# A change to a kernel

A Trainium2 kernel in Tile. Each change is traced through the code before it is run; then its result is given, and at the end why.

## The inputs

From the reference program:

~~~python
kernel_name = 'mk_gnn_ffn_d4_gnn_r16_bab3b4'
~~~

The reference program's inputs, by name, type and shape:

~~~text
x: float32 [625, 512]
src: int32 [20000]
dst: int32 [20000]
edge_attr_4: float32 [20000, 4]
edge_attr_8: float32 [20000, 8]
L0_gnn_W1: float32 [512, 512]
L0_gnn_b1: float32 [512]
L0_gnn_W2: float32 [512, 512]
L0_gnn_b2: float32 [512]
L0_ffn_Ws: float32 [512, 8]
L0_ffn_bs: float32 [8]
L0_ffn_W1: float32 [8, 512, 128]
L0_ffn_b1: float32 [8, 128]
L0_ffn_W2: float32 [8, 128, 512]
L0_ffn_b2: float32 [8, 512]
L1_gnn_W_up0: float32 [128, 128]
L1_gnn_W_up1: float32 [128, 128]
L1_gnn_W_mlp1: float32 [8, 64]
L1_gnn_W_mlp2: float32 [64, 64]
L1_gnn_W_mlp3: float32 [64, 64]
L1_gnn_W_mlp4: float32 [64, 512]
L1_gnn_W_out0: float32 [256, 128]
L1_gnn_W_out1: float32 [256, 128]
L1_ffn_W1: float32 [128, 512]
L1_ffn_b1: float32 [128]
L1_ffn_W2: float32 [128, 128]
L1_ffn_b2: float32 [128]
L1_ffn_W3: float32 [512, 128]
L1_ffn_b3: float32 [512]
L2_gnn_W: float32 [512, 1024]
L2_gnn_b: float32 [512]
L2_ffn_W_ih: float32 [4, 2048, 512]
L2_ffn_W_hh: float32 [4, 2048, 512]
L2_ffn_b_ih: float32 [4, 2048]
L2_ffn_b_hh: float32 [4, 2048]
L2_ffn_W_sel: float32 [4, 1536]
L2_ffn_b_sel: float32 [4]
L3_gnn_W_l: float32 [512, 512]
L3_gnn_b_l: float32 [512]
L3_gnn_W_r: float32 [512, 512]
L3_gnn_gamma: float32 [512]
L3_gnn_beta: float32 [512]
L3_ffn_w_q: float32 [512, 512]
L3_ffn_keys: float32 [8, 256, 2, 32]
L3_ffn_weight_down_embed: float32 [4096, 512]
L3_ffn_weight_up_embed: float32 [4096, 512]
~~~

## The kernel

This version passes the check below. Parts that the changes do not touch are left out, as marked.

~~~python
import math
from contextlib import ExitStack
import concourse.bass as bass
import concourse.tile as tile
from concourse import mybir
from concourse.bass import ds
from concourse.masks import make_identity
from concourse._compat import with_exitstack
F32 = mybir.dt.float32
BF16 = mybir.dt.bfloat16
F16 = mybir.dt.float16
I32 = mybir.dt.int32
# ... lines 13 to 19 left out
DVE = mybir.EngineType.DVE
# ... lines 21 to 27 left out
EG = 4
# ... lines 29 to 34 left out
def kernel_body(ctx: ExitStack, tc: tile.TileContext, a: dict, out: bass.AP):
# ... lines 36 to 91 left out
    with tc.tile_pool(name="ab1", bufs=1) as ab1:
# ... lines 93 to 117 left out
        with tc.tile_pool(name="abw", bufs=2) as abw, \
                tc.tile_pool(name="abps0", bufs=1, space=PSUM) as psum:
# ... lines 120 to 154 left out
        with tc.tile_pool(name="ab", bufs=1) as ab, \
                tc.tile_pool(name="abps", bufs=1, space=PSUM) as abps:
# ... lines 157 to 169 left out
            with tc.tile_critical(), ExitStack() as sems:
                te, ac, ve = nc.tensor, nc.scalar, nc.vector
                p2d, d2p, p2e, e2p, p2a, a2p = (
                    sems.enter_context(nc.semaphore(f"ab_{n}"))
                    for n in ("p2d", "d2p", "p2e", "e2p", "p2a", "a2p"))
                def take(engine, sem, n):
                    engine.wait_ge(sem, n).then_inc(sem, -n)
# ... lines 177 to 188 left out
                ve.sem_inc(p2d, EG)
                for i in range(NT):
                    name, only, cur, end = loop(ve, "d", i)
                    nc.br(name, engines=only)
                    with nc.body(name, valid_engines=only):
                        j = ve.snap(cur, min_val=0, max_val=EJ - EG)
                        for v in range(EG):
                            ve.tensor_scalar(hd[v], nodes[:, tok(i)], dst_f[:, ds(j + v, 1)], None,
                                             ALU.is_equal).wait_op(p2d, v + 1, "sem-ge")
# ... lines 198 to 207 left out
                def layers(ends):
                    for k in ends:
                        out_ = (h1, h2, h3w[:, ds(ac.snap(o3, min_val=0, max_val=LAST), 2 * P)])[k]
                        ac.activation(out_, hid[k], AF.Silu, scale=s2 if k else s1).wait_op(
                            p2a, 3 - k, "sem-ge").then_inc(a2p, 1)
# ... lines 213 to 216 left out
                ac.sem_inc(a2p, 3)
                ac.sem_inc(e2p, 2)
# ... lines 219 to 234 left out
                def layer(k):
                    rhs = (ea8[:, ds(te.snap(at, min_val=0, max_val=LAST), 2 * P)], h1, h2)[k]
                    te.matmul(hid[k], (wm1, wm2, wm3)[k], rhs, start=True, stop=True).wait_op(
                        a2p, 2 if k == 2 else 3, "sem-ge").then_inc(p2a, 1)
# ... lines 239 to 241 left out
                for i in range(NT):
# ... lines 243 to 247 left out
                    with nc.body(name, valid_engines=only):
                        for v in range(EG):
                            for k, part in enumerate(parts):
                                mm = te.matmul(acc[i % 2][k][:, 0:part.stop - part.start], hd[v],
                                               hs[v][:, part], start=False, stop=False)
                                if k == 0:
                                    mm.wait_op(d2p, v + 1, "sem-ge")
                            mm.then_inc(p2d, 1)
# ... lines 256 to 269 left out
        with tc.tile_pool(name="abps2", bufs=2, space=PSUM) as psum:
# ... lines 271 to 278 left out
    with tc.tile_pool(name="w0", bufs=1) as w0:
# ... lines 280 to 299 left out
        with tc.tile_pool(name="l0", bufs=1) as l0, tc.tile_pool(name="l0w", bufs=2) as l0w, \
                tc.tile_pool(name="l0ps", bufs=2, space=PSUM) as psum:
# ... lines 302 to 378 left out
    with tc.tile_pool(name="l1", bufs=1) as l1:
# ... lines 380 to 394 left out
        with tc.tile_pool(name="l1u", bufs=1) as l1u, tc.tile_pool(name="l1uw", bufs=2) as l1uw, \
                tc.tile_pool(name="l1ups", bufs=2, space=PSUM) as psum:
# ... lines 397 to 413 left out
        with tc.tile_pool(name="ed", bufs=1) as ed, \
                tc.tile_pool(name="eacc", bufs=1, space=PSUM) as eacc:
# ... lines 416 to 429 left out
            with tc.tile_critical(), ExitStack() as sems:
                te, ac, ve, gp = nc.tensor, nc.scalar, nc.vector, nc.gpsimd
                TURN = (0, 2, 1, 3)
                h3w = h3T.rearrange("p g e -> p (g e)")
                def semaphore(name):
                    return sems.enter_context(nc.semaphore(f"l1_{name}"))
                def take(engine, sem, n):
                    engine.wait_ge(sem, n).then_inc(sem, -n)
                p2d_t, p2d_s, p2a, p2e, e2p, a2p, a2p_h, d2a, d2p, d2d, d2g, g2g, g2d_arm = (semaphore(n) for n in (
                    "p2d_t", "p2d_s", "p2a", "p2e", "e2p", "a2p", "a2p_h", "d2a", "d2p", "d2d", "d2g", "g2g", "g2d_arm"))
                g2d = [semaphore(f"g2d{v}") for v in range(EG)]
# ... lines 441 to 447 left out
                ve.sem_inc(d2g, EG)
                for v in range(EG):
                    gp.inc_swdge_sem([g2d[v]], [16], mode="add")
                for i in range(NT):
                    name, only, cur, end = loop(gp, "g", i)
                    nc.br(name, engines=only)
                    with nc.body(name, valid_engines=only):
                        j = gp.snap(cur, min_val=0, max_val=EJ - EG)
                        for v in range(EG):
                            gp.tensor_copy(who[:, v:v + 1], src_i[:, ds(j + TURN[v], 1)]).wait_op(
                                d2g, v + 1, "sem-ge").then_inc(g2g, 1)
                            take(gp, g2g, 1)
                            gp.inc_swdge_sem([g2d[v]], [16], mode="sub")
                            gp.sem_inc(g2d_arm, 1)
                            gp.indirect_dma_start(
                                out=se[v].rearrange("p m v -> p (m v)"), out_offset=None, in_=up,
                                in_offset=bass.IndirectOffsetOnAxis(ap=who[:, v:v + 1],
                                                                    axis=0)).then_inc(g2d[v], 16)
# ... lines 466 to 469 left out
                for i in range(NT):
                    name, only, cur, end = loop(ve, "d", i)
                    nc.br(name, engines=only)
                    with nc.body(name, valid_engines=only):
                        j = ve.snap(cur, min_val=0, max_val=EJ - EG)
                        for v in range(EG):
# ... lines 476 to 478 left out
                            ve.tensor_scalar(hot[b], nodes[:, tok(i)],
                                             dst_f[:, ds(j + TURN[v], 1)], None, ALU.is_equal).wait_op(p2d_s, v + 1, "sem-ge")
                            take(ve, g2d_arm, 1)
                            ve.wait_ge(g2d[v], 16)
                            ve.tensor_scalar(d1, se[v][:, 1, :], y[1], None, ALU.mult).then_inc(
                                d2d, 1)
                            ve.scalar_tensor_tensor(d2, se[v][:, 2, :], y[2], d1, ALU.mult,
                                                    ALU.add).wait_op(
                                d2d, 3 * v + 1, "sem-ge").then_inc(d2d, 1)
                            ve.tensor_tensor(
                                aw[b], tp[v][:, 0:256].rearrange("p (k v) -> p k v", k=2),
                                se[v][:, 0:1, :].to_broadcast([P, 2, 128]), ALU.mult).wait_op(
                                p2d_t, v + 1, "sem-ge").then_inc(d2a, 1)
                            ve.scalar_tensor_tensor(d3, se[v][:, 3, :], y[3], d2, ALU.mult,
                                                    ALU.add).wait_op(
                                d2d, 3 * v + 2, "sem-ge").then_inc(d2d, 1)
                            ve.scalar_tensor_tensor(
                                msg[b][1][:, 1:4, :],
                                tp[v][:, 256:384].unsqueeze(1).to_broadcast([P, 3, 128]), y[0],
                                se[v][:, 1:4, :], ALU.mult, ALU.mult).then_inc(d2g, 1)
                            ve.tensor_tensor(msg[b][1][:, 0, :], tp[v][:, 384:512], d3,
                                             ALU.mult).wait_op(
                                d2d, 3 * v + 3, "sem-ge").then_inc(d2p, 1)
# ... lines 502 to 507 left out
                cg, less_g = ac.alloc_register("l1_cols"), ac.alloc_register("l1_less")
# ... lines 509 to 514 left out
                ac.sem_inc(e2p, 2)
                for i in range(NT):
# ... lines 517 to 520 left out
                    with nc.body(name, valid_engines=only):
                        j = ac.snap(cur, min_val=0, max_val=EJ - EG)
                        for v in range(EG):
# ... lines 524 to 530 left out
                            for m in range(4):
                                last = ac.activation(msg[b][0][:, m, :], aw[b][:, min(m, 1), :],
                                                     AF.Copy, scale=ea4[:, m, ds(j + TURN[v], 1)])
                                if m == 0:
                                    last.wait_op(d2a, v + 1, "sem-ge")
                            last.then_inc(a2p, 1)
# ... lines 537 to 549 left out
                def radial(v):
# ... lines 551 to 553 left out
                    if v == 0:
                        mm.wait_op(a2p_h, 1, "sem-ge")
                    mm.then_inc(p2d_t, 1)
                def sums(i, v, n):
                    for k in range(2):
# ... lines 559 to 561 left out
                        mm.wait_op(d2p if k else a2p, n, "sem-ge").then_inc(p2d_s if k else p2a, 1)
                te.sem_inc(p2d_s, 2)
                te.sem_inc(p2a, 2)
# ... lines 565 to 603 left out
        with tc.tile_pool(name="l1ow", bufs=2) as l1ow, \
                tc.tile_pool(name="l1ops", bufs=2, space=PSUM) as psum:
# ... lines 606 to 624 left out
    with tc.tile_pool(name="w2", bufs=1) as w2:
# ... lines 626 to 628 left out
        with tc.tile_pool(name="rk", bufs=1) as rk, tc.tile_pool(name="rkw", bufs=3) as rkw:
# ... lines 630 to 651 left out
            with tc.tile_pool(name="rkps0", bufs=1, space=PSUM) as psum:
# ... lines 653 to 674 left out
            df, big = (rk.tile([128, steps], F32, name=n) for n in ("df", "big"))
            cnt = rk.tile([128, 1], F32, name="moved")
            flag = rk.tile([1, 1], I32, name="flag")
            with tc.tile_pool(name="rkps", bufs=1, space=PSUM) as psum:
# ... lines 679 to 681 left out
                with tc.tile_critical(), ExitStack() as sems:
                    te, ac, ve = nc.tensor, nc.scalar, nc.vector
                    three = [PE, mybir.EngineType.Activation, DVE]
                    class Channel:
                        def __init__(self, name, reader):
                            self.sem = sems.enter_context(nc.semaphore(name))
                            self.reader, self.n = reader, 0
                        def mark(self, ins):
                            ins.then_inc(self.sem, 1)
                            self.n += 1
                            return self, self.n
                    def after(ins, token):
                        return ins.wait_op(token[0].sem, token[1], "sem-ge") if token else ins
# ... lines 695 to 699 left out
                    a2p, p2a, p2d, d2a, a2d, d2p, d2d = channels
# ... lines 701 to 705 left out
                    with nc.body("rk_sweep", valid_engines=three):
                        ready = [None] * 3
                        for old, new in ((vs[0], vs[1]), (vs[1], vs[0])):
# ... lines 709 to 715 left out
                            for s in range(4):
# ... lines 717 to 746 left out
                                elif s == 3:
# ... lines 748 to 755 left out
                                    for ch in chunks:
# ... lines 757 to 760 left out
                                        ready[ch] = d2a.mark(wait(ve, t))
# ... lines 762 to 772 left out
                        d2p.mark(wait(ve, dd))
                        ready = d2a.mark(wait(ve, dd))
# ... lines 775 to 780 left out
            with tc.tile_pool(name="rkps2", bufs=2, space=PSUM) as psum:
# ... lines 782 to 797 left out
        with tc.tile_pool(name="l2", bufs=1) as l2, tc.tile_pool(name="l2w", bufs=2) as l2w, \
                tc.tile_pool(name="l2ps", bufs=2, space=PSUM) as psum:
# ... lines 800 to 820 left out
        with tc.tile_pool(name="gxk", bufs=1) as gxk:
            nT = gxk.tile([128, NC, N], F32, name="nT")
            with tc.tile_pool(name="gxn", bufs=1) as gxn, \
                    tc.tile_pool(name="gxps0", bufs=2, space=PSUM) as psum:
# ... lines 825 to 827 left out
            with tc.tile_pool(name="gxw", bufs=2) as gxw, \
                    tc.tile_pool(name="gxps", bufs=3, space=PSUM) as psum:
# ... lines 830 to 862 left out
        M, CH = 12, 4
        LC = (N - 1) // M
        Q0 = LC // CH // 2
        with tc.tile_pool(name="ls", bufs=1) as ls, \
                tc.tile_pool(name="lsps", bufs=1, space=PSUM) as psum:
            xr = ls.tile([128, 8 * LC], F32, name="xr")
# ... lines 869 to 871 left out
            wsel = ls.tile([128, 8, 8], F32, name="wsel")
            nc.sync.dma_start(wsel, a["L2_ffn_W_selhc"])
            ringv = ls.tile([128, 128 * M * CH + 4 * CH], F32, name="ring")
            ring = ringv[:, 0:128 * M * CH].rearrange("p (h c m r b) -> p h c m r b", h=2, c=16,
                                                      m=M, b=4)
            NS = LC // CH
            seen = ls.tile([128, NS * 8 * M], F32, name="seen")
            nc.vector.memset(seen, 1e6)
            now = ls.tile([128, 8 * M], F32, name="now")
            nc.vector.memset(now, 2e6)
            cc = ls.tile([128, 8 * M + 1], F32, name="cc")
            cs = cc[:, 1:8 * M + 1].rearrange("p (k m two) -> p k m two", k=4, two=2)[:, :, :, 0]
            ff = ls.tile([128, 8 * M], F32, name="ff")
            nc.vector.memset(ff, 0.0)
            h = ls.tile([128, 4, M], F32, name="h")
            hm = ls.tile([128, 4, 4, M], F32, name="hm")
            col = {n: ls.tile([128, w], F32, name=n) for n, w in
                   (("tig", 256), ("tf", 128), ("to", 128), ("txi", 256), ("txf", 256),
                    ("ui", 8 * M), ("uf", 8 * M), ("gig", 8 * M), ("gf", 4 * M), ("go", 4 * M),
# ... lines 891 to 898 stand in the diff
            ix_f = ls.tile([M, 1], F32, name="ix_f")
            mdv = ls.tile([M, 5 * M + 1], F32, name="md")
            md = mdv[:, 0:4 * M].rearrange("p (c m) -> p c m", m=M)
            nc.vector.memset(mdv, 0.0)
            nc.vector.tensor_copy(mdv[:, 4 * M:5 * M], ident[0:M, 0:M])
            nc.vector.tensor_copy(mdv[:, 5 * M:5 * M + 1], ident[0:M, 0:1])
            cells = ls.tile([1, 1], F32, name="cells")
            W1 = 5 * M + 1
            wj = ls.tile([1, W1], F32, name="wj")
            wtab = ls.tile([1, 4 * W1], F32, name="wtab")
            nc.vector.memset(wtab, 0.0)
# ... lines 910 to 915 left out
            wc = ls.tile([1, W1], F32, name="wc")
            nc.vector.tensor_copy(wc, wtab[:, 0:W1])
            hs = ls.tile([128, 4, M], F32, name="hs")
            tick = ls.tile([1, 1], F32, name="tick")
            nc.vector.memset(hs, 0.0)
            state = ls.tile([128, 2, 4, M], F32, name="state")
            df, dq, dr = (ls.tile([128, 8 * M], F32, name=n) for n in ("df", "dq", "dr"))
            ind = ls.tile([128, M + 1], F32, name="ind")
            nc.vector.memset(ind, 0.0)
            awake = ls.tile([128, M], F32, name="awake")
            nc.vector.memset(awake, 1.0)
            flag = ls.tile([1, 1], F32, name="flag")
            cell = ls.tile([M, 4, M], F32, name="cell")
# ... lines 929 to 931 left out
            mbv = psum.tile([128, 5 * M + 1], F32, name="mb")
            mb = mbv[:, 0:4 * M].rearrange("p (c m) -> p c m", m=M)
            up = mbv[:, 4 * M:5 * M].bitcast(I32).unsqueeze(1).to_broadcast([128, 4, M])
# ... lines 935 to 942 left out
            zero = ls.tile([1, 512], BF16, name="zero")
            nc.vector.memset(zero, 0.0)
            g0 = ls.tile([128, 4, 4], F32, name="g0")
            nc.sync.dma_start(g0, gx[:, 0:4, 0, :])
            c0, h0 = ls.tile([128, 4], F32, name="c0"), ls.tile([128, 4], F32, name="h0")
            s3 = [ls.tile([128, 4], F32, name=f"s3{i}") for i in range(3)]
            nc.scalar.activation(s3[0], g0[:, 0, :], AF.Sigmoid)
            nc.scalar.activation(s3[1], g0[:, 1, :], AF.Tanh)
            nc.vector.tensor_tensor(c0, s3[0], s3[1], ALU.mult)
            nc.scalar.activation(s3[1], c0, AF.Tanh)
            nc.scalar.activation(s3[2], g0[:, 3, :], AF.Sigmoid)
            nc.vector.tensor_tensor(h0, s3[1], s3[2], ALU.mult)
            nc.gpsimd.memset(hall, 0.0)
            nc.vector.tensor_copy(hall[:, 0, :], h0)
            nc.vector.tensor_copy(cs, c0.unsqueeze(2).to_broadcast([128, 4, M]))
            nc.vector.tensor_copy(h, h0.unsqueeze(2).to_broadcast([128, 4, M]))
            with tc.tile_critical(), ExitStack() as sems:
                def semaphore(name):
# ... lines 961 to 974 stand in the diff
                    else:
                        engine.br_ne(go_on, 0, on_true=first, on_false=end)
                te = nc.tensor
                at, left, any_r, hot_r, go_on, test = (te.alloc_register(f"ls_{n}") for n in (
                    "at", "left", "any", "hot", "go_on", "test"))
                none = 0x4B000000
                only = [PE]
                def gates(c, lhs, dst, o, w, ks, first, last):
                    mms = []
                    for k in ks:
                        for j in range(4):
# ... lines 986 to 991 left out
                te.reg_mov(at, 8 * CH * Q0)
                te.reg_mov(left, CH)
# ... lines 994 to 999 left out
                def logits(of_h):
                    if not of_h:
                        step = te.snap(at, min_val=0, max_val=8 * (LC - 1))
                        te.matmul(pl, ident[:, 0:M], xr[:, ds(step, 8)], start=True, stop=False)
                    for k in range(4):
# ... lines 1005 to 1007 left out
                        if k == 0:
                            mm.wait_op(d2p_h if of_h else a2p, 1, "sem-ge")
                    return mm
                def new_hot(engine, hot, most, test):
                    engine.reg_mov(hot, 0)
                    for c, bit in ((1, 7), (2, 11), (3, 15)):
                        engine.reg_alu(test, most, bit, ALU.logical_shift_right)
                        engine.reg_alu(test, test, 1, ALU.bitwise_and)
                        engine.reg_alu(test, test, c, ALU.mult)
                        engine.reg_add(hot, hot, test)
                def most_of(engine, most, cells_r):
                    engine.reg_alu(most, cells_r, (7 - M // 2) * 0x1111, ALU.add)
                    engine.reg_alu(most, most, 0x8888, ALU.bitwise_and)
                te.br_ne(left, 0, on_true="ls_step", on_false="ls_end")
# ... lines 1022 to 1024 left out
                with nc.body("ls_h", valid_engines=only):
                    logits(True).then_inc(p2d, 1)
# ... lines 1027 to 1031 left out
                for c in (1, 0, 2, 3):
                    with nc.body(f"ls_hot{c}", valid_engines=only):
                        gates(c, h, pig, 0, 256, (0, 1), True, False)
                        te.matmul(mbv, ones[0:M, :], mdv, start=True, stop=True).wait_op(
                            d2p_m, 1, "sem-ge").then_inc(p2d, 1)
                        gates(c, h, pig, 0, 256, (2, 3), True, True)[-1].then_inc(p2d, 1)
                        te.reg_load(any_r, cells.bitcast(I32)).wait_op(d2p_f, 1, "sem-ge")
# ... lines 1039 to 1063 left out
                with nc.body("ls_close", valid_engines=only):
                    others(False).then_inc(p2d_x, 1)
                    te.br_eq(hot_r, 1, on_true="ls_rest1", on_false="ls_back0")
                for c, nxt in ((0, "ls_back2"), (2, "ls_rest3")):
                    with nc.body(f"ls_back{c}", valid_engines=only):
                        te.br_eq(hot_r, c, on_true=f"ls_rest{c}", on_false=nxt)
                for c in (1, 0, 2, 3):
                    with nc.body(f"ls_rest{c}", valid_engines=only):
                        for dst, o in ((pf, 256), (po, 384)):
                            mms = gates(c, hm[:, c], dst, o, 128, range(4), True, True)
                            if o == 256:
                                mms[0].wait_op(d2p_o, 1, "sem-ge")
                            mms[-1].then_inc(p2d, 1)
                        te.br("ls_next")
                with nc.body("ls_next", valid_engines=only):
                    for sem in (d2p_h, d2p_m, d2p_f, d2p_o, a2p):
                        take(te, sem, 1)
                    te.reg_add(at, at, 8)
                    te.reg_add(left, left, -1)
                    te.br_eq(left, 1, on_true="ls_count", on_false="ls_near")
                with nc.body("ls_count", valid_engines=only):
                    te.wait_ge(g2p_e, 1)
                    te.matmul(pcnt, ones[:, 0:1], ind, start=True, stop=True).wait_op(
                        d2p_h, 1, "sem-ge")
                    for i in range(2):
                        te.matmul(pm[:, i:i + 1], ind[:, i:i + M], ones[:, 0:1], start=True,
                                  stop=True)
                    take(te, g2p_e, 1)
                    te.br("ls_near")
                with nc.body("ls_near", valid_engines=only):
                    te.br_eq(left, 0, on_true="ls_chunk", on_false="ls_step")
                with nc.body("ls_chunk", valid_engines=only):
                    te.reg_mov(left, CH)
                    most_of(te, test, any_r)
                    te.br_eq(test, 0, on_true="ls_wrap", on_false="ls_new")
# ... lines 1099 to 1101 left out
                with nc.body("ls_wrap", valid_engines=only):
                    te.br_lt(at, 8 * LC, on_true="ls_mid", on_false="ls_pass")
                with nc.body("ls_mid", valid_engines=only):
                    logits(False)
                    te.reg_load(go_on, flag.bitcast(I32)).wait_op(d2p_h, 1, "sem-ge")
                    te.br_eq(go_on, 0, on_true="ls_end0", on_false="ls_h")
                with nc.body("ls_pass", valid_engines=only):
                    te.reg_mov(at, 0)
                    te.reg_load(go_on, flag.bitcast(I32)).wait_op(d2p_e, 1, "sem-ge")
                    take(te, d2p_e, 1)
                    te.br_eq(go_on, 0, on_true="ls_end1", on_false="ls_step")
                with nc.body("ls_end0", valid_engines=only):
                    te.matmul(pl, h[:, 3, :], wsel[:, 3, :], start=False, stop=True)
                    te.br("ls_end")
                with nc.body("ls_end1", valid_engines=only):
# ... lines 1117 to 1125 stand in the diff
                    n = 0
                def mark(ins):
                    ins.then_inc(d2d, 1)
                    Count.n += 1
                    return Count.n
                def after(ins, n, sem=None):
                    return ins.wait_op(sem or d2d, n, "sem-ge")
                def gv(t, g=2):
                    return t.rearrange("p (g b m) -> p g b m", g=g, m=M)
                def tv(t, g=2):
                    return t.rearrange("p (g b r) -> p g b r", g=g, r=32)[:, :, :, 0:M]
                def hot_input(o, g):
# ... lines 1138 to 1146 stand in the diff
                ve.reg_mov(on_v, 1)
                ve.reg_mov(own_v, 1)
                ve.reg_mov(left_v, CH)
                take(ve, filled_v, 1)
                ve.br_ne(on_v, 0, on_true="ls_v", on_false="ls_vend")
                with nc.body("ls_v", valid_engines=only_v):
                    Count.n = 1
                    n = mark(after(ve.max(mx, pl), 1, p2d))
                    n = mark(after(ve.max_index(ix, mx, pl), n))
                    n = mark(after(ve.tensor_copy(ix_f, ix[:, 0:1]), n))
                    after(ve.scalar_tensor_tensor(
                        md, cell, ix_f, mdv[:, 4 * M:5 * M].unsqueeze(1).to_broadcast([M, 4, M]),
                        ALU.is_equal, ALU.mult), n).then_inc(d2p_m, 1)
                    after(ve.scalar_tensor_tensor(wj, mbv[0:1], 1.0, wc, ALU.mult, ALU.mult,
                                                  accum_out=cells), 2, p2d).then_inc(d2p_f, 1)
# ... lines 1162 to 1170 stand in the diff
                def last_gates(f_input, o_input):
                    n = mark(after(ve.transpose(col["tf"], pf[:, 0:128]), 4, p2d))
                    after(ve.tensor_tensor(gv(col["gf"], 1), tv(col["tf"], 1), f_input(), ALU.add),
                          n).then_inc(d2a, 1)
                    mark(after(ve.tensor_tensor(cc[:, 2:8 * M + 1:2], col["si"], col["tg"],
                                                ALU.mult), 3, a2d))
                    n = mark(after(ve.transpose(col["to"], po[:, 0:128]), 5, p2d))
                    ve.wait_ge(d2d, n)
                    after(ve.tensor_tensor_scan(cc[:, 0:8 * M], ff, cc[:, 1:8 * M + 1], 0.0,
                                                ALU.mult, ALU.add), 4, a2d).then_inc(d2a, 1)
                    ve.tensor_tensor(gv(col["go"], 1), tv(col["to"], 1), o_input(),
                                     ALU.add).then_inc(d2a, 1)
                with nc.body("ls_va", valid_engines=only_v):
                    n = mark(after(ve.transpose(col["tig"], pig[:, 0:256]), 3, p2d))
# ... lines 1185 to 1200 stand in the diff
                    n = mark(after(ve.transpose(col["txi"], px[:, 0:256]), 1, p2d_x))
# ... lines 1202 to 1215 stand in the diff
                    after(ve.tensor_tensor(h, *flat, ALU.mult), 1, a2d).then_inc(d2p_h, 1)
# ... lines 1217 to 1227 stand in the diff
                with nc.body("ls_vl", valid_engines=only_v):
                    take(ve, s2d_e, 1)
                    take(ve, g2d_e, 1)
                    take(ve, a2d_e, 1)
                    ve.tensor_reduce(flag, pcnt, AX.X, ALU.add)
                    ve.scalar_tensor_tensor(
                        mdv[:, 4 * M:5 * M],
                        pm[:, ds(ve.snap(own_v, min_val=0, max_val=1), 1)].to_broadcast([M, M]),
                        0.0, mdv[:, 4 * M:5 * M], ALU.is_gt, ALU.mult)
                    ve.tensor_copy(awake, mbv[:, 4 * M:5 * M])
                    ve.reg_mov(own_v, 1)
                    ve.br("ls_vh")
                with nc.body("ls_vh", valid_engines=only_v):
                    new_h().then_inc(d2a, 1)
                    ve.br_eq(left_v, 0, on_true="ls_chunk_v", on_false="ls_v")
                with nc.body("ls_chunk_v", valid_engines=only_v):
                    ve.wait_ge(d2d, 1).then_inc(d2a_e, 1)
                    for sem in (d2g_e, d2s_e):
                        ve.sem_inc(sem, 1)
                    ve.reg_load(on_v, flag.bitcast(I32))
                    ve.reg_mov(left_v, CH)
                    most_of(ve, any_v, any_v)
                    ve.br_eq(any_v, 0, on_true="ls_turn", on_false="ls_new_v")
                with nc.body("ls_new_v", valid_engines=only_v):
                    new_hot(ve, hot_v, any_v, ring_v)
                    ve.tensor_copy(wc, wtab[:, ds(ve.snap(hot_v, min_val=0, max_val=3) * W1, W1)])
# ... lines 1254 to 1262 stand in the diff
                    ve.wait_ge(a2d_e, 1)
                    Count.n = 1
                    for i, state_of in enumerate((h, cs)):
                        n = mark(ve.copy_predicated(state[:, i], up, state_of))
                    n = mark(ve.tensor_copy(mdv[:, 4 * M:5 * M], ident[0:M, 0:M]))
                    ve.wait_ge(d2d, n)
                    for i, (state_of, first) in enumerate(((h, h0), (cs, c0))):
                        mark(ve.tensor_copy(state_of[:, :, 1:M], state[:, i, :, 0:M - 1]))
                        n = mark(ve.tensor_copy(state_of[:, :, 0:1], first.unsqueeze(2)))
                    ve.wait_ge(d2d, n).then_inc(d2p_e, 1)
                    ve.sem_inc(d2d, 1 - n)
                    ve.reg_mov(t_v, 0)
                    ve.reg_mov(own_v, guess_v)
                    ve.reg_mov(guess_v, 0)
                    ve.br("ls_go_v")
                with nc.body("ls_go_v", valid_engines=only_v):
                    ve.br_ne(on_v, 0, on_true="ls_v", on_false="ls_vend")
                nc.switch_bb("ls_vend")
                ac = nc.scalar
                on_a, t_a, less_a = (ac.alloc_register(f"ls_a{n}") for n in range(3))
                def step_h():
                    return hallv[:, ds(ac.snap(t_a, min_val=0, max_val=LC - 1), 1)].rearrange(
                        "p r b m -> p (r b) m")
                ac.reg_mov(t_a, CH * Q0)
                only_a = [mybir.EngineType.Activation]
                ac.sem_inc(a2p, 1)
                ac.sem_inc(a2d_e, 1)
                ac.sem_inc(a2g_e, 1)
                nc.br("ls_a", engines=only_a)
                with nc.body("ls_a", valid_engines=only_a):
                    for u in range(CH):
                        ac.activation(col["si"], col["gig"][:, 0:4 * M], AF.Sigmoid).wait_op(
                            d2a, 5 * u + 1, "sem-ge")
                        ac.activation(col["tg"], col["gig"][:, 4 * M:8 * M], AF.Tanh).then_inc(
                            a2d, 1)
                        ac.activation(ff[:, 1:8 * M:2], col["gf"], AF.Sigmoid).wait_op(
                            d2a, 5 * u + 2, "sem-ge").then_inc(a2d, 1)
                        ac.activation(col["tc"], cc[:, 1:8 * M + 1:2], AF.Tanh).wait_op(
                            d2a, 5 * u + 3, "sem-ge").then_inc(a2p, 1)
                        ac.activation(col["so"], col["go"], AF.Sigmoid).wait_op(
                            d2a, 5 * u + 4, "sem-ge").then_inc(a2d, 1)
                        ac.activation(step_h(), hs, AF.Identity).wait_op(
                            d2a, 5 * u + 5, "sem-ge").then_inc(a2a, 1)
                        ac.reg_add(t_a, t_a, 1)
                        ac.reg_alu(less_a, t_a, LC, ALU.is_lt)
                        ac.reg_alu(t_a, t_a, less_a, ALU.mult)
                        ac.activation(hs, step_h(), AF.Identity).wait_op(
                            a2a, u + 1, "sem-ge").then_inc(a2d, 1)
                    take(ac, a2a, CH)
                    take(ac, d2a, 5 * CH)
                    take(ac, d2a_e, 1)
                    take(ac, g2a_e, 1)
                    nv = now.rearrange("p (s k m) -> p s k m", s=2, m=M)
                    ac.activation(nv[:, 0], h, AF.Identity)
                    ac.activation(nv[:, 1], cs, AF.Identity).then_inc(a2a_e, 1)
                    ac.wait_ge(a2a_e, 1).then_inc(a2g_e, 1)
                    ac.sem_inc(a2d_e, 1)
                    take(ac, a2a_e, 1)
                    ac.reg_load(on_a, flag.bitcast(I32))
                    ac.br_ne(on_a, 0, on_true="ls_a", on_false="ls_aend")
                nc.switch_bb("ls_aend")
# ... lines 1324 to 1398 stand in the diff
                only_s = [mybir.EngineType.SP]
                gxv = gx[:, :, 1:N, :].rearrange("p c (m r) b -> p c m (r b)", m=M)
                def fill(half, r):
                    for c in range(16):
# ... lines 1403 to 1409 stand in the diff
                sy.reg_mov(next_s, 4 * CH * (Q0 + 1))
                sy.reg_mov(on_s, 1)
                sy.br_ne(on_s, 0, on_true="ls_s1", on_false="ls_send")
                for half in (1, 0):
                    with nc.body(f"ls_s{half}", valid_engines=only_s):
                        fill(half, sy.snap(next_s, min_val=0, max_val=4 * (LC - CH)))
                        sy.reg_add(next_s, next_s, 4 * CH)
                        sy.br_lt(next_s, 4 * LC, on_true=f"ls_sw{half}", on_false=f"ls_sz{half}")
                    with nc.body(f"ls_sz{half}", valid_engines=only_s):
# ... lines 1419 to 1425 stand in the diff
                nc.switch_bb("ls_send")
    with tc.tile_pool(name="l3", bufs=1) as l3:
        wl = l3.tile([128, NC, D], F32, name="wl")
        nc.sync.dma_start(wl, a["L3_gnn_W_lT"].rearrange("(c p) d -> p c d", p=128))
        wr = l3.tile([128, NC, D], F32, name="wr")
        nc.sync.dma_start(wr, a["L3_gnn_W_rT"].rearrange("(c p) d -> p c d", p=128))
        bgb = l3.tile([128, 3, NC], F32, name="bgb")
        for i, name in enumerate(("b_l", "gamma", "beta")):
            nc.sync.dma_start(bgb[:, i, :], a[f"L3_gnn_{name}c"])
        wq = l3.tile([128, NC, D], F32, name="wq")
        nc.sync.dma_start(wq, a["L3_ffn_w_q"].rearrange("(c p) d -> p c d", p=128))
# ... lines 1437 to 1442 left out
        with tc.tile_pool(name="l3g", bufs=1) as l3g, tc.tile_pool(name="l3w", bufs=2) as l3w, \
                tc.tile_pool(name="l3ps", bufs=2, space=PSUM) as psum:
# ... lines 1445 to 1462 left out
            for c in range(NC):
                cols = slice(c * 128, (c + 1) * 128)
                for i, (o, w) in enumerate(HALVES):
# ... lines 1466 to 1489 left out
        with tc.tile_pool(name="pr", bufs=1) as pr, tc.tile_pool(name="prw", bufs=2) as prw, \
                tc.tile_pool(name="prps", bufs=2, space=PSUM) as psum:
# ... lines 1492 to 1605 left out
~~~

## The check

Each version is built for the chip and then run in the instruction-level simulator with its race detector on. The run must end, and the outputs must be finite and agree with the reference within bounds. A version can fail by a data race, a semaphore race, a deadlock, NaN or inf, wrong values, a read of memory that it has not written, or a refusal by the build. The simulator fills memory that was never written with NaN and refuses most reads of bytes that still belong to an earlier tile. Tile gives a tile its slot at its first write; tiles of one tag take their slots in the order in which the code first writes them, while other ready work may be reordered; a deadlock over slots is found when the kernel is built.

## Change 1, to the kernel above

~~~diff
--- before.py
+++ after.py
@@ -891,8 +891,8 @@
                     ("si", 4 * M), ("tg", 4 * M), ("tc", 4 * M), ("so", 4 * M))}
             mbx = ls.tile([128, 4, M], F32, name="mbx")
             hot_m = ls.tile([128, M], F32, name="hot_m")
-            gm = ls.tile([128, 4, 4, 4, M], F32, name="gm")
-            g2 = ls.tile([128, 2, 8 * M], F32, name="g2")
+            gm = ls.tile([128, 4, 16 * M], F32, name="gm")
+            g2 = ls.tile([128, 2, 16 * M], F32, name="g2")
             gs = ls.tile([128, 16 * M], F32, name="gs")
             mx = ls.tile([M, 8], F32, name="mx")
             ix = ls.tile([M, 8], U32, name="ix")
@@ -961,14 +961,13 @@
                     return sems.enter_context(nc.semaphore(f"ls_{name}"))
                 def take(engine, sem, n):
                     engine.wait_ge(sem, n).then_inc(sem, -n)
-                p2d, d2a, a2d, d2d, a2p, d2g, g2d, g2g, p2d_x, a2a = (semaphore(n) for n in (
-                    "p2d", "d2a", "a2d", "d2d", "a2p", "d2g", "g2d", "g2g", "p2d_x", "a2a"))
+                p2d, d2a, a2d, d2d, a2p, g2g, p2d_x, a2a = (semaphore(n) for n in (
+                    "p2d", "d2a", "a2d", "d2d", "a2p", "g2g", "p2d_x", "a2a"))
                 d2p_h, d2p_m, d2p_f, d2p_o = (semaphore(f"d2p_{n}") for n in "hmfo")
                 d2p_e, d2a_e, d2g_e, d2s_e, s2d_e, g2d_e, a2d_e, a2g_e, a2a_e, g2p_e, g2a_e = (
                     semaphore(f"{n}_e") for n in ("d2p", "d2a", "d2g", "d2s", "s2d", "g2d", "a2d",
                                                   "a2g", "a2a", "g2p", "g2a"))
-                freed, filled, filled_v, landed = (semaphore(n) for n in (
-                    "freed", "filled", "filled_v", "landed"))
+                filled_v, landed = (semaphore(n) for n in ("filled_v", "landed"))
                 def back(engine, go_on, half, first, second, end):
                     if half == 0:
                         engine.br_eq(go_on, 0, on_true=end, on_false=second)
@@ -1117,9 +1116,12 @@
                     te.br("ls_end")
                 nc.switch_bb("ls_end")
                 ve = nc.vector
-                hot_v, on_v, t_v, left_v, any_v, half_v, ring_v, own_v, guess_v = (
-                    ve.alloc_register(f"ls_v{n}") for n in range(9))
+                hot_v, on_v, t_v, left_v, any_v, half_v, ring_v, own_v, guess_v, at_v = (
+                    ve.alloc_register(f"ls_v{n}") for n in range(10))
                 only_v = [DVE]
+                of_cell = [mb[:, c].unsqueeze(1).unsqueeze(1).to_broadcast([128, 4, 4, M])
+                           for c in range(4)]
+                gm4 = gm.rearrange("p c (g b m) -> p c g b m", g=4, m=M)
                 hallv = hall[:, 1:N, :].rearrange("p (m r) b -> p r b m", m=M)
                 GW = M * CH * 4
                 class Count:
@@ -1138,9 +1140,13 @@
                     r = ve.snap(ring_v, min_val=0, max_val=GW * 28 + 4 * (CH - 1)) + o * GW
                     return ringv[:, ds(r, g * GW)].rearrange(
                         "p (g m r b) -> p g r b m", g=g, m=M, b=4)[:, :, 0]
+                def cell_input(c):
+                    r = ve.snap(at_v, min_val=0, max_val=GW * 16 + 4 * (CH - 1)) + c * 4 * GW
+                    return ringv[:, ds(r, 4 * GW)].rearrange(
+                        "p (g m r b) -> p g r b m", g=4, m=M, b=4)[:, :, 0]
                 for sem, n in ((d2p_h, 1), (d2d, 1), (a2d, 2)):
                     ve.sem_inc(sem, n)
-                for r in (hot_v, half_v, ring_v):
+                for r in (hot_v, half_v, ring_v, at_v):
                     ve.reg_mov(r, 0)
                 ve.reg_mov(t_v, CH * Q0)
                 ve.reg_mov(guess_v, 1)
@@ -1162,9 +1168,6 @@
                     ve.tensor_tensor(hm, h.unsqueeze(1).to_broadcast([128, 4, 4, M]),
                                      mb.unsqueeze(2).to_broadcast([128, 4, 4, M]),
                                      ALU.mult).then_inc(d2p_o, 1)
-                    take(ve, g2d, 2)
-                    n = mark(ve.tensor_copy(mbx, mb))
-                    ve.wait_ge(d2d, n).then_inc(d2g, 1)
                     ve.reg_load(any_v, cells.bitcast(I32))
                     ve.br_eq(any_v, none, on_true="ls_va", on_false="ls_vo")
                     begun = Count.n
@@ -1185,16 +1188,21 @@
                     after(ve.tensor_tensor(gv(col["gig"]), tv(col["tig"]), hot_input(0, 2), ALU.add),
                           n).then_inc(d2a, 1)
                     last_gates(lambda: hot_input(2, 1), lambda: hot_input(3, 1))
-                    ve.sem_inc(d2d, begun + 10 - Count.n)
+                    ve.sem_inc(d2d, begun + 17 - Count.n)
                     ve.br("ls_vt")
                 with nc.body("ls_vo", valid_engines=only_v):
                     Count.n = begun
+                    n = mark(ve.tensor_copy(mbx, mb))
+                    for c in range(4):
+                        m = mark(ve.tensor_tensor(gm4[:, c], cell_input(c), of_cell[c], ALU.mult))
+                    ve.wait_ge(d2d, n)
                     mark(ve.tensor_copy(hot_m, mbx.rearrange("p c m -> p (c m)")[:, ds(ve.snap(
                         hot_v, min_val=0, max_val=3) * M, M)]))
                     hot = hot_m.unsqueeze(1).unsqueeze(1).to_broadcast([128, 2, 4, M])
                     n = mark(after(ve.transpose(col["tig"], pig[:, 0:256]), 3, p2d))
                     n = mark(after(ve.tensor_tensor(gv(col["ui"]), tv(col["tig"]), hot, ALU.mult), n))
-                    ve.wait_ge(g2d, 1)
+                    m = mark(after(ve.tensor_tensor(g2, gm[:, 0:2], gm[:, 2:4], ALU.add), m))
+                    n = mark(after(ve.tensor_tensor(gs, g2[:, 0], g2[:, 1], ALU.add), m))
                     n = mark(after(ve.tensor_tensor(col["ui"], col["ui"], gs[:, 0:8 * M], ALU.add),
                                    n))
                     ve.wait_ge(d2d, n)
@@ -1202,14 +1210,13 @@
                     after(ve.tensor_tensor(gv(col["gig"]), tv(col["txi"]), gv(col["ui"]), ALU.add),
                           n).then_inc(d2a, 1)
                     n = mark(ve.transpose(col["txf"], px[:, 256:512]))
-                    ve.wait_ge(g2d, 2)
                     u = mark(after(ve.tensor_tensor(
                         gv(col["uf"]), tv(col["txf"]), gv(gs[:, 8 * M:16 * M]), ALU.add), n))
                     ve.wait_ge(d2d, u)
                     last_gates(lambda: gv(col["uf"][:, 0:4 * M], 1),
                                lambda: gv(col["uf"][:, 4 * M:8 * M], 1))
                     take(ve, p2d_x, 1)
-                    assert Count.n == begun + 10, Count.n - begun
+                    assert Count.n == begun + 17, Count.n - begun
                     ve.br("ls_vt")
                 flat = [col[q].rearrange("p (b m) -> p b m", m=M) for q in ("so", "tc")]
                 def new_h():
@@ -1217,11 +1224,12 @@
                     ve.memset(tick, 0.0).then_inc(d2d, 1)
                     return after(ve.copy_predicated(hs, up, h), 1)
                 with nc.body("ls_vt", valid_engines=only_v):
-                    Count.n = begun + 10
+                    Count.n = begun + 17
                     take(ve, a2d, 4)
                     take(ve, p2d, 5)
                     take(ve, d2d, Count.n)
                     ve.reg_add(ring_v, ring_v, 4)
+                    ve.reg_add(at_v, at_v, 4)
                     ve.reg_add(left_v, left_v, -1)
                     ve.reg_add(t_v, t_v, 1)
                     ve.br_eq(left_v, 0, on_true="ls_vl", on_false="ls_vh")
@@ -1254,9 +1262,9 @@
                     ve.br("ls_turn")
                 with nc.body("ls_turn", valid_engines=only_v):
                     ve.reg_alu(half_v, half_v, 1, ALU.bitwise_xor)
-                    ve.reg_alu(ring_v, half_v, 16 * GW, ALU.mult)
-                    ve.reg_alu(any_v, hot_v, 4 * GW, ALU.mult)
-                    ve.reg_add(ring_v, ring_v, any_v)
+                    ve.reg_alu(at_v, half_v, 16 * GW, ALU.mult)
+                    ve.reg_alu(ring_v, hot_v, 4 * GW, ALU.mult)
+                    ve.reg_add(ring_v, ring_v, at_v)
                     take(ve, filled_v, 1)
                     ve.br_eq(t_v, LC, on_true="ls_pass_v", on_false="ls_go_v")
                 with nc.body("ls_pass_v", valid_engines=only_v):
@@ -1324,75 +1332,44 @@
                 gp = nc.gpsimd
                 on_g, s_g, less_g = (gp.alloc_register(f"ls_g{n}") for n in range(3))
                 only_g = [mybir.EngineType.Pool]
-                gp.sem_inc(g2d, 2)
-                gp.sem_inc(g2d_e, 1)
                 gp.reg_mov(s_g, (Q0 - 1) * 8 * M)
                 gp.reg_mov(on_g, 1)
-                gp.br_ne(on_g, 0, on_true="ls_g0", on_false="ls_gend")
-                for half in range(2):
-                    with nc.body(f"ls_g{half}", valid_engines=only_g):
-                        take(gp, filled, 1)
-                        n = 0
-                        for u in range(CH):
-                            for g in range(2):
-                                for q in range(2):
-                                    ins = gp.tensor_tensor(
-                                        gm[:, :, 2 * g + q],
-                                        ring[:, half, 2 * g + q::4, :, u, :].rearrange(
-                                            "p c m b -> p c b m"),
-                                        mbx.unsqueeze(2).to_broadcast([128, 4, 4, M]),
-                                        ALU.mult)
-                                    ins.wait_op(d2g, u + 1, "sem-ge").then_inc(g2g, 1)
-                                gv = gm[:, :, 2 * g:2 * g + 2].rearrange(
-                                    "p c g b m -> p c (g b m)")
-                                gp.tensor_tensor(g2, gv[:, 0:2], gv[:, 2:4], ALU.add).wait_op(
-                                    g2g, n + 2, "sem-ge").then_inc(g2g, 1)
-                                gp.tensor_tensor(
-                                    gs[:, g * 8 * M:(g + 1) * 8 * M], g2[:, 0], g2[:, 1],
-                                    ALU.add).wait_op(g2g, n + 3, "sem-ge").then_inc(g2d, 1)
-                                n += 3
-                            old = seen[:, ds(gp.snap(s_g, min_val=0, max_val=(NS - 1) * 8 * M),
-                                             8 * M)] if u < 2 else None
-                            def tt(out, x, y, op, m=None):
-                                ins = gp.tensor_tensor(out, x, y, op)
-                                if m is not None:
-                                    ins.wait_op(g2g, m, "sem-ge")
-                                ins.then_inc(g2g, 1)
-                            awk = awake.unsqueeze(1).to_broadcast([128, 8, M])
-                            if u == 0:
-                                take(gp, a2g_e, 1)
-                                tt(df, now, old, ALU.subtract)
-                                tt(dq, now, now, ALU.mult)
-                                gp.tensor_scalar(dq, dq, 2.0 ** -41, 2.0 ** -41, ALU.mult,
-                                                 ALU.add).wait_op(g2g, n + 2, "sem-ge").then_inc(
-                                    g2g, 1)
-                                tt(df, df, df, ALU.mult)
-                                tt(df, df, dq, ALU.subtract, n + 4)
-                                gp.tensor_scalar(dq, df, 0.0, None, ALU.is_gt).wait_op(
-                                    g2g, n + 5, "sem-ge").then_inc(g2g, 1)
-                                for i, w in enumerate((4 * M, 2 * M, M)):
-                                    tt(dq[:, 0:w], dq[:, 0:w], dq[:, w:2 * w], ALU.add, n + 6 + i)
-                                tt(ind[:, 1:M + 1], dq[:, 0:M], awake, ALU.mult, n + 9)
-                                n += 10
-                                gp.wait_ge(g2g, n).then_inc(g2p_e, 1)
-                            if u == 1:
-                                dr3, old3, now3 = (t.rearrange("p (k m) -> p k m", m=M) for t in (
-                                    dr, old, now))
-                                tt(dr3, old3, awk, ALU.mult)
-                                tt(old, old, dr, ALU.subtract, n + 1)
-                                tt(dr3, now3, awk, ALU.mult, n + 2)
-                                tt(old, old, dr, ALU.add, n + 3)
-                                n += 4
-                                gp.wait_ge(g2g, n).then_inc(g2a_e, 1)
-                                gp.reg_add(s_g, s_g, 8 * M)
-                                gp.reg_alu(less_g, s_g, NS * 8 * M, ALU.is_lt)
-                                gp.reg_alu(s_g, s_g, less_g, ALU.mult)
-                        gp.wait_ge(g2g, n).then_inc(g2g, -n)
-                        gp.sem_inc(freed, 1)
-                        take(gp, d2g, CH)
-                        take(gp, d2g_e, 1)
-                        gp.reg_load(on_g, flag.bitcast(I32)).then_inc(g2d_e, 1)
-                        back(gp, on_g, half, "ls_g0", "ls_g1", "ls_gend")
+                gp.br_ne(on_g, 0, on_true="ls_g", on_false="ls_gend")
+                with nc.body("ls_g", valid_engines=only_g):
+                    old = seen[:, ds(gp.snap(s_g, min_val=0, max_val=(NS - 1) * 8 * M), 8 * M)]
+                    def tt(out, x, y, op, m=None):
+                        ins = gp.tensor_tensor(out, x, y, op)
+                        if m is not None:
+                            ins.wait_op(g2g, m, "sem-ge")
+                        ins.then_inc(g2g, 1)
+                    take(gp, a2g_e, 1)
+                    tt(df, now, old, ALU.subtract)
+                    tt(dq, now, now, ALU.mult)
+                    gp.tensor_scalar(dq, dq, 2.0 ** -41, 2.0 ** -41, ALU.mult, ALU.add).wait_op(
+                        g2g, 2, "sem-ge").then_inc(g2g, 1)
+                    tt(df, df, df, ALU.mult)
+                    tt(df, df, dq, ALU.subtract, 4)
+                    gp.tensor_scalar(dq, df, 0.0, None, ALU.is_gt).wait_op(
+                        g2g, 5, "sem-ge").then_inc(g2g, 1)
+                    for i, w in enumerate((4 * M, 2 * M, M)):
+                        tt(dq[:, 0:w], dq[:, 0:w], dq[:, w:2 * w], ALU.add, 6 + i)
+                    tt(ind[:, 1:M + 1], dq[:, 0:M], awake, ALU.mult, 9)
+                    gp.wait_ge(g2g, 10).then_inc(g2p_e, 1)
+                    awk = awake.unsqueeze(1).to_broadcast([128, 8, M])
+                    dr3, old3, now3 = (t.rearrange("p (k m) -> p k m", m=M) for t in (dr, old, now))
+                    tt(dr3, old3, awk, ALU.mult)
+                    tt(old, old, dr, ALU.subtract, 11)
+                    tt(dr3, now3, awk, ALU.mult, 12)
+                    tt(old, old, dr, ALU.add, 13)
+                    gp.reg_add(s_g, s_g, 8 * M)
+                    gp.reg_alu(less_g, s_g, NS * 8 * M, ALU.is_lt)
+                    gp.reg_alu(s_g, s_g, less_g, ALU.mult)
+                    gp.wait_ge(g2g, 14).then_inc(g2a_e, 1)
+                    gp.wait_ge(g2g, 14).then_inc(g2d_e, 1)
+                    take(gp, g2g, 14)
+                    take(gp, d2g_e, 1)
+                    gp.reg_load(on_g, flag.bitcast(I32))
+                    gp.br_ne(on_g, 0, on_true="ls_g", on_false="ls_gend")
                 nc.switch_bb("ls_gend")
                 sy = nc.sync
                 on_s, next_s = sy.alloc_register("ls_on_s"), sy.alloc_register("ls_next_s")
@@ -1403,7 +1380,6 @@
                         sy.dma_start(ring[:, half, c].rearrange("p m r b -> p m (r b)"),
                                      gxv[:, c, :, ds(r, 4 * CH)]).then_inc(landed, 16)
                     take(sy, landed, 16 * 16)
-                    sy.sem_inc(filled, 1)
                     sy.sem_inc(filled_v, 1)
                 sy.sem_inc(s2d_e, 1)
                 fill(0, 4 * CH * Q0)
@@ -1419,7 +1395,6 @@
                         sy.reg_mov(next_s, 0)
                         sy.br(f"ls_sw{half}")
                     with nc.body(f"ls_sw{half}", valid_engines=only_s):
-                        take(sy, freed, 1)
                         take(sy, d2s_e, 1)
                         sy.reg_load(on_s, flag.bitcast(I32)).then_inc(s2d_e, 1)
                         back(sy, on_s, 1 - half, "ls_s1", "ls_s0", "ls_send")
~~~

### Trace

1. The diff, in order:
   - `gm` becomes [128,4,192] and `g2` becomes [128,2,192] (formerly [128,2,96]).
   - Semaphores `d2g`, `g2d`, `freed` and `filled` go.
   - Register `at_v`, list `of_cell`, view `gm4` and function `cell_input` are new. `at_v` is set to 0 at the start.
   - `ls_v` loses `take(ve, g2d, 2)`, the marked copy to `mbx`, and `ve.wait_ge(d2d, n)`.
   - `ls_va` pads to `begun + 17`.
   - `ls_vo` gains the copy, four products and two sums on DVE, and loses two `g2d` waits.
   - `ls_vt` takes the new total and steps `at_v`. `ls_turn` recomputes both offsets.
   - Pool keeps only the convergence test, in one body `ls_g`.
   - SP loses `filled` and `freed`.

2. Shapes. M=12 and CH=4 give GW=192. The ring holds 2*16*12*4*4 = 6144 floats, plus 16 spare. `cell_input(3)` at the largest offset starts at 3072+12+3*768 = 5388 and ends at 6156, within 6160. Its view is [128,4,4,12] after `[:, :, 0]`, and so are `gm4[:, c]` and `of_cell[c]`. The channel index is 4*cell+gate, which matches the old `2 * g + q::4`. `gs[:, 0:96]` still holds gates 0 and 1, the rest gates 2 and 3. Growth is 768 bytes per partition. Each product has one PSUM input (`mb`) and one SBUF input, which is legal on VectorE.

3. Does the `d2d` count in `ls_vo` close? `Count.n = 1`, then max 2, max_index 3, `ix_f` 4, so `begun` is 4.
   - Copy 5, products 6 to 9 (m=9), `wait_ge(d2d, 5)`, `hot_m` 10, `tig` 11, `ui` 12.
   - `g2` waits 9 and makes 13; `gs` waits 13 and makes 14; `ui` waits 14 and makes 15.
   - `txi` 16, `txf` 17, `uf` 18, then `tf` 19, `cc` 20, `to` 21.
   - 21 = 4+17, so the assert holds. `uf` waits 17, past `gs`.

4. In `ls_va`: `tig` 5, `tf` 6, `cc` 7, `to` 8, then `sem_inc` of 13 gives 21. The last wait, for 8, is passed before that increment. `ls_vt` takes 21 on either path, leaving 0, and the `tick` memset makes 1.

5. Pool, one trip: `df` 1, `dq` 2, scalar 3 (waits 2), square 4, subtract 5 (waits 4), compare 6 (waits 5), halvings 7, 8, 9 (waits 6, 7, 8), `ind` 10 (waits 9), then `g2p_e`. `dr` 11, `old` 12 (waits 11), `dr` 13 (waits 12), `old` 14 (waits 13). `g2a_e` and `g2d_e` rise at 14, and 14 is taken. The square reads `df` from instruction 1, and the scalar before it waits for 2, so it is ordered.

6. Does losing the initial `g2d_e` starve `ls_vl`? ACT seeds `a2g_e` with 1, so the first `ls_g` trip runs at once and raises `g2p_e`, `g2a_e` and `g2d_e`. Each later trip follows ACT's next `a2g_e`. One raise meets one take per chunk. The flag load of trip k precedes trip k+1's `g2d_e`, so DVE's next flag write comes after it.

7. Can SP overwrite ring bytes still being read? SP fills half 0, then half 1, then takes `d2s_e`. DVE raises that in `ls_chunk_v` after `ve.wait_ge(d2d, 1)`, with every product counted in the 21 already taken. Only DVE reads the ring now, so `freed` is not needed. `filled_v` follows the landing of all 16 DMAs, and `at_v` starts at 0 and later at `half*3072`, the half just filled.

8. `mb` is read later than before. PE's next `mbv` matmul waits `d2p_m` 1, raised by the next step's `md` instruction, after `ls_vt` took `d2d`. The products have finished by then.

9. The removed block in `ls_v` also ordered what follows it. What stands now is:
   - `ve.scalar_tensor_tensor(wj, mbv[0:1], 1.0, wc, ..., accum_out=cells), 2, p2d).then_inc(d2p_f, 1)`
   - `ve.tensor_tensor(hm, ...).then_inc(d2p_o, 1)`
   - `ve.reg_load(any_v, cells.bitcast(I32))`

   Is the load ordered behind the write to `cells`? Before, the copy to `mbx` stood after the write on the same queue, and `ve.wait_ge(d2d, n)` held the sequencer until that copy completed. ScalarE and VectorE queues are strict FIFO, so the write had completed as well. Now DVE's last wait before the load is the one attached to the `wj` instruction itself, for `p2d` 2. It is met before that instruction runs, so it shows nothing of that instruction's own completion. Neither `d2p_f` nor `d2p_o` is waited on by DVE.

10. Could issue order save it? The Trainium skill's PSUM page separates engine instructions from those the sequencer executes, and says the sequencer waits only for earlier engine instructions to be dispatched, not to complete. Its VectorE page adds that the drain does not make a same-engine read-after-write safe. A register load into the sequencer can therefore read `cells` while the `wj` write is pending.
    - First trip: nothing printed writes `cells` before, so the load may find unwritten bytes.
    - Middle trip: it may find the previous step's word, and `br_eq(any_v, none, ...)` may take the wrong path.
    - Last trip: the same, and `most_of(ve, any_v, any_v)` then uses that word.

    The other loads agree on what is needed: PE's `te.reg_load(any_r, ...)` waits `d2p_f` 1, and `ve.reg_load(on_v, flag...)` follows `ve.wait_ge(d2d, 1)`. This suspicion stays open: a write and a read of `cells` with nothing between them.

11. Weighing. Counts, ring addressing, Pool's chain and SP's handover all close. The unordered pair on `cells` occurs in every step on every schedule, from the first one. Stale or unwritten contents, and wrong branches after them, would be its consequences, while a race detector should name the pair itself. The forecast is a data race on `cells`. The remaining doubt is whether a register load on DVE is treated as ordered behind that engine's own writes.

Verdict before the run: it fails with a data race (chance of passing: 22 in 100).

### Result

The version failed with a data race.

~~~text
RaceCondition: Single-core race (core 0)
READ(cells_4059) without proper synchronization with prior op WRITE(cells_4059) which is DVE instruction #2226, but this READ is only synchronized with DVE instructions through #2225.
Prior Instruction I-4519 : DVE TensorScalarPtr wait:S[ls_p2d]>=2 out=[dt.float32@wj_4060_set:[[61, 1], [1, 61]], dt.float32@cells_4059_set:[[1, 1], [1, 1]]] in=[dt.float32@mb_4096_set:[[61, 1], [1, 61]], 1, dt.float32@wc_4079_set:[[61, 1], [1, 61]]] op0=AluOpType.mult reverse0=False op1=AluOpType.mult reverse1=False apply_transpose=False is_tensor_scalar_addr=False is_scalar_tensor_tensor=True is_tensor_tensor_scan=False negate_second_output=False  update:S[ls_d2p_f]++1
Current Instruction I-4521 : DVE TensorLoad out=[R[DVE_ls_v4]] in=[dt.int32@cells_4059_set:[[1, 1], [1, 1]]] 
~~~

## Trying a fix

Steps 9 and 10 found this: the write is #2226, the `wj` instruction, covered only through #2225, and the `TensorLoad` is `ve.reg_load(any_v, ...)`. The removed `ve.wait_ge(d2d, n)` set it off. The repair counts `wj` on `d2d`, waits, then raises `d2p_f`.

~~~diff
--- before.py
+++ after.py
@@ -1164,9 +1164,10 @@
                         md, cell, ix_f, mdv[:, 4 * M:5 * M].unsqueeze(1).to_broadcast([M, 4, M]),
                         ALU.is_equal, ALU.mult), n).then_inc(d2p_m, 1)
-                    after(ve.scalar_tensor_tensor(wj, mbv[0:1], 1.0, wc, ALU.mult, ALU.mult,
-                                                  accum_out=cells), 2, p2d).then_inc(d2p_f, 1)
+                    n = mark(after(ve.scalar_tensor_tensor(wj, mbv[0:1], 1.0, wc, ALU.mult, ALU.mult,
+                                                           accum_out=cells), 2, p2d))
                     ve.tensor_tensor(hm, h.unsqueeze(1).to_broadcast([128, 4, 4, M]),
                                      mb.unsqueeze(2).to_broadcast([128, 4, 4, M]),
                                      ALU.mult).then_inc(d2p_o, 1)
+                    ve.wait_ge(d2d, n).then_inc(d2p_f, 1)
                     ve.reg_load(any_v, cells.bitcast(I32))
                     ve.br_eq(any_v, none, on_true="ls_va", on_false="ls_vo")
~~~

`wj` brings `d2d` to 5, and the wait for 5 holds the load until `cells` is written. `d2p_f` then rises once per step, as before, so PE stays covered. `begun` becomes 5, both paths end at 22, and the offsets of 17 and the assert still hold. PE's inputs to `hm` do not need `d2p_f`, so no cycle arises. A second fault in the new products or Pool's handover remains the main risk. Chance of passing: 86 in 100.

The patched version passed the check.

The run confirms the order on `cells`, with `begun` 5 and both paths ending at 22; the patched version was not run on a chip. The patch cures the fault: the wait rests on the producing instruction's own count, and no part of the change is given up. `d2p_f` now rises from DVE's queue after `hm` has been issued, so PE's load of `cells` can begin no earlier than that. No other printed load needs mending.

## Why change 1 failed

The message names the unordered pair, and the rule behind it is on the Trainium skill's PSUM page: the sequencer waits for the dispatch of earlier engine instructions, not for their completion. Before the change the protection was a by-product: the copy to `mbx` ended after the write, DVE being strict FIFO, and its wait preceded the load. A chip would be exposed too: `any_v` could be stale or unwritten, and DVE could branch differently from PE (not run).

The trace in hindsight. Steps 9 and 10 decided it and hold. The result settles the doubt left in step 11: the check does not treat a register load on DVE as ordered behind that engine's own write. The patched version keeps the rest of this change, with the `d2d` totals of steps 3 and 4 one higher, so its pass supports steps 3 to 8 in the simulator. No second fault was named. The consequences listed in step 10 were not run.

To carry over. When a marked instruction and its wait leave a block, list what follows their old place and leaned on that wait, sequencer reads such as a `reg_load` of an `accum_out` included, and find what still orders each.
